# A change to a kernel

A Trainium2 kernel in raw Bass. Each change is traced through the code before it is run; then its result is given, and at the end why.

## The kernel

This version passes the check below. Parts that the changes do not touch are left out, as marked.

~~~python
from contextlib import ExitStack
import numpy as np
import concourse.bass as bass
from concourse import mybir
P = 128
F32 = mybir.dt.float32
F32R = mybir.dt.float32r
BF16 = mybir.dt.bfloat16
I32 = mybir.dt.int32
U32 = mybir.dt.uint32
ALU = mybir.AluOpType
ACT = mybir.ActivationFunctionType
AX = mybir.AxisListType
T, D = 2048, 256
KD = D // P
# ... lines 16 to 18 left out
PAD = 4
EPS = 1e-5
HA, HV, TAPS = 6, 64, 4
# ... lines 22 to 34 left out
def now(it, k=1, n=1):
    return (it + 1) * n + k
def before(it, k=1, n=1):
    return it * n + k
def build(nc, t, out):
    ctx = ExitStack()
    with ctx:
        def sb(name, shape, dt=F32):
            return ctx.enter_context(nc.sbuf_tensor(name, shape, dt))
        def sem(name):
            return ctx.enter_context(nc.semaphore(name))
# ... lines 46 to 50 left out
        xTh = sb("xTh", [P, KD, PAD + T], F32R)
        xTl = sb("xTl", [P, KD, PAD + T], F32R)
        xTf = sb("xTf", [P, KD, 2, CH])
        xn = sb("xn", [P, T // P, XW])
        stats = sb("stats", [P, TPC, 6])
# ... lines 56 to 58 left out
        minus_half = sb("minus_half", [P, 32])
        ident = sb("ident_sb", [P, P])
# ... lines 61 to 65 left out
        def xcols(it, t0=0, n=TPC):
# ... lines 67 to 105 left out
        def tail_pool(pool, tl, it):
# ... lines 107 to 110 left out
            pool.tensor_tensor(rstd[:], vareps[:], minus_half[:, 0:TPC], ALU.pow).then_inc(tl.rstd_ready, 1)
        def tail_pe(pe, tl, it):
            pe.wait_ge(tl.xn_ready, now(it + tl.turn0, TPC, TPC))
            for k in range(KD):
                for i in range(TPC):
                    last = pe.transpose(psY[:, k, i * P:(i + 1) * P], xn[:, it * TPC + i, k * P:(k + 1) * P], ident[:])
            last.then_inc(tl.xT_ready, 1)
        def tail_act(act, tl, it):
            act.wait_ge(tl.xT_ready, now(it + tl.turn0))
            act.activation(xTh[:, :, bass.ds(it * CH + tl.base, CH)], psY[:], ACT.Copy).then_inc(tl.xh_ready, 1)
        def tail_rows_act(act, tl, it):
            act.wait_ge(tl.xT_ready, now(it + tl.turn0))
            act.activation(xTf[:, :, it % 2], psY[:], ACT.Copy).then_inc(tl.xh_ready, 1)
# ... lines 124 to 126 left out
        recurrence(nc, t, x, xn, xTh, xTl, xTf, yT, psY, bank, t0, tl, credit, tail_stats_dve, tail_xn_dve, tail_split_dve,
                   tail_pool, tail_pe, tail_act, tail_rows_act, early_sem, ident, minus_half, m, consts_in, x_chunk)
        nc.clear_and_free_semaphores(early_sems)
        nc.all_engine_barrier()
        ffn_sems = {}
        stored = sem("stored")
        common = (x, xn, xTh, xTl, xTf, stats, meanvar, vareps, rstd, minus_half, bank, sem)
# ... lines 134 to 140 stand in the diff
    return [p // 32 if u == 0 else 4 + (p % 64) // 32 for p in range(P)]
def recurrence(nc, t, x, xn, xTh, xTl, xTf, yT, psY, bank, t0, tl, credit, tail_stats_dve, tail_xn_dve, tail_split_dve,
               tail_pool, tail_pe, tail_act, tail_rows_act, osem, ident, minus_half, m, consts_in, x_chunk):
    ctx = ExitStack()
    with ctx:
        def sb(name, shape, dt=F32):
            return ctx.enter_context(nc.sbuf_tensor(name, shape, dt))
        sem = osem
# ... lines 149 to 246 left out
        with nc.Block() as block:
            @block.sync
            def _(sp):
                def rows(c):
                    tiles = slice(c * TPC, (c + 1) * TPC)
# ... lines 252 to 271 left out
            def _(pe):
# ... lines 273 to 275 left out
                def angles(it, u):
# ... lines 277 to 279 left out
                    for j in range(TAPS):
                        for k in range(KD):
                            cols = bass.ds(it * CH + PAD - TAPS + 1 + j, CH)
                            for wt, xx in ((wfh, xTh), (wfl, xTh), (wfh, xTl)):
                                last = pe.matmul(psV[:, u], wt[:, k, j, u * P:(u + 1) * P], xx[:, k, cols],
# ... lines 285 to 288 left out
                def project(it, dst, wh, wl, c0, c1):
                    n = 0
                    for k in range(KD):
                        cols = bass.ds(it * CH + PAD, CH)
                        for wt, xx in ((wh, xTh), (wl, xTh), (wh, xTl)):
                            last = pe.matmul(dst, wt[:, k, c0:c1], xx[:, k, cols],
# ... lines 295 to 310 left out
                def betas(it):
                    pe.wait_ge(sgl_ready, now(it))
                    for u in range(UNITS):
                        pe.matmul(psB[:, u], sel[:, 2 + u], sgh[:], start=True, stop=False)
                        last = pe.matmul(psB[:, u], sel[:, 2 + u], sgl[:], start=False, stop=True)
                    last.then_inc(beta_ready, 1)
                def alphas(it):
                    pe.wait_ge(o2_ready, before(it, NOUT, NOUT))
                    for u in range(UNITS):
                        pe.matmul(psF[:, u], sel[:, u], sgh[:], start=True, stop=False)
                        last = pe.matmul(psF[:, u], sel[:, u], sgl[:], start=False, stop=True)
                    last.then_inc(alpha_ready, 1)
                def squares(it):
                    if it == 0:
                        pe.wait_ge(gate_in, 16 * len(gate_loads))
                    for g in range(GT):
                        pe.wait_ge(sq_ready, now(it, g + 1, GT))
                        for i in range(TPC):
                            last = pe.matmul(psB[:, 0, i * HA:(i + 1) * HA], sq[:, g, i * P:(i + 1) * P],
# ... lines 330 to 332 left out
                def rms_spread(it, u):
                    pe.wait_ge(rms_ready, now(it, u + 1, NRMS))
                    heads = (4, 5, 4, 5) if u else (0, 1, 2, 3)
                    for i in range(TPC):
                        for j, h in enumerate(heads):
                            last = pe.matmul(psF[32 * j:32 * (j + 1), u, i * P:(i + 1) * P],
# ... lines 339 to 341 left out
                def project_out(it):
# ... lines 343 to 346 left out
                    for i in range(TPC):
                        for g in range(GT):
                            last = pe.matmul(yT[:, i * D:(i + 1) * D], sq[:, g, i * P:(i + 1) * P], wof[:, g],
                                             start=g == 0, stop=g == GT - 1)
                    last.then_inc(tl.y_ready, 1)
                def project_out_by_head(it, g):
                    pe.wait_ge(o2_ready, now(it, g // 2 + 1, NOUT))
                    for i in range(TPC):
                        last = pe.matmul(yT[:, i * D:(i + 1) * D], sq[:, g, i * P:(i + 1) * P], wof[:, g],
# ... lines 356 to 744 left out
        def sb(name, shape, dt=F32):
            return octx.enter_context(nc.sbuf_tensor("f_" + name, shape, dt))
# ... lines 747 to 760 left out
        self.both = sb("both", [P, NE, TPC], BF16)
# ... lines 762 to 779 left out
        self.back = nc.dram_tensor("back", (2 * 2 * T, D), F32, kind="Internal").ap()
# ... lines 781 to 823 left out
XW = 272
FILLS = 8
NGRP = T // P // TPC
PART = (17, 22)
NG = sum(PART)
YB = 4
# ... lines 830 to 838 left out
    earlier = ORDER[:ORDER.index((kind, i))]
# ... lines 840 to 846 left out
def tile_no(turn, j):
    return turn * NG + j
def uses(n, i, ring):
    return (n - 1 - i) // ring + 1 if n > i else 0
# ... lines 851 to 857 left out
        mm = pe.matmul(dst[:, 0:NE], xT[:, k, b // TPC % 2, b % TPC * P:(b % TPC + 1) * P], m.r_raw[:, k], start=k == 0, stop=k == KD - 1)
# ... lines 859 to 878 left out
        mm = pe.matmul(dst[:, NE * TPC:COUNTS], m.ones[:], m.both[:, :, i], start=i == 0, stop=i == TPC - 1, skip_group_check=True)
# ... lines 880 to 885 left out
        self.dve, self.m, self.turn, self.g, self.n = dve, m, turn, g, 0
# ... lines 887 to 949 left out
class Table:
    def __init__(self, dve, m, turn, part):
        self.dve, self.m, self.turn, self.part, self.n = dve, m, turn, part, 0
# ... lines 953 to 956 left out
    def tiles(self):
        dve, m = self.dve, self.m
        half = P / 2 - 0.5
        self.step(dve.tensor_tensor(m.cnt[:], m.next[:], m.first_row[:], ALU.subtract))
        self.step(dve.tensor_scalar(m.tiles_e[:], m.cnt[:], half if self.part else -half, 1.0 / P, ALU.add, ALU.mult))
        self.step(dve.tensor_scalar(m.tiles_e[:], m.tiles_e[:], MAGIC, -MAGIC, ALU.add, ALU.add))
        if self.part:
            self.step(dve.tensor_copy(m.next[:], m.first_row[:]))
            self.step(dve.tensor_tensor(m.tiles_e[:], m.tiles_e[:], m.done[:], ALU.subtract))
            self.step(dve.tensor_tensor(m.weight[:, 0:NE - 1], m.done[:, 0:NE - 1], m.done[:, 1:NE], ALU.subtract))
            self.step(dve.tensor_copy(m.weight[:, NE - 1:NE], m.done[:, NE - 1:NE]))
            self.step(dve.tensor_tensor(m.weight[:], m.weight[:], m.tiles_e[:], ALU.add))
# ... lines 969 to 1007 left out
def experts(nc, m, x, xn, xTh, xTl, xTf, stats, meanvar, vareps, rstd, minus_half, bank, osem, sems, ident, last, lead=None,
            out=None, stored=None):
    G, G0 = NG, PART[0]
# ... lines 1011 to 1014 left out
    turn = int(last)
    g3 = NGRP - 1
    ctx = ExitStack()
    def sem(name):
        if name not in sems:
            sems[name] = osem("f_" + name)
        return sems[name]
    with ctx:
        def sb(name, shape, dt=F32):
            return ctx.enter_context(nc.sbuf_tensor(f"f{turn + 1}_{name}", shape, dt))
# ... lines 1025 to 1033 left out
        back = sb("back", [P, NGRP, 2, TPC, D]) if last else None
# ... lines 1035 to 1040 left out
        dn_done, y_done = sem("dn"), sem("y")
        aimed = sem("aimed")
        y_out = [sem(f"y_out{i}") for i in range(YB)]
        back_in = [[sem(f"back_in{g}{e}") for e in range(2)] for g in range(NGRP)]
        mix_done, x_new = sem("mix"), sem("x_new")
        def tiles(j):
            return tile_no(turn, j)
# ... lines 1048 to 1050 left out
        with nc.Block() as block:
            @block.sync
            def _(sp):
                def load(j):
# ... lines 1055 to 1061 left out
                    row = sp.value_load(m.row[0:1, j:j + 1], min_val=0, max_val=NE * T - P)
# ... lines 1063 to 1066 left out
                def bring(g):
                    if g == 0:
                        for r in range(YB):
                            sp.wait_ge(y_out[r], 16 * uses(tile_no(turn, G), r, YB))
                    for e in range(2):
                        r0 = (2 * turn + e) * T + g * TPC * P
                        sp.dma_start(back[:, g, e], m.back[r0:r0 + TPC * P].rearrange("(b p) d -> p b d", p=P))\
                          .then_inc(back_in[g][e], 16)
                for s in range(-3, STEPS):
                    if 0 <= s + 3 < G:
# ... lines 1077 to 1082 stand in the diff
                    for g in range(NGRP):
                        sp.wait_ge(mix_done, g + 1)
# ... lines 1085 to 1088 left out
            def _(pool):
                def send_back(j):
                    g = tiles(j)
                    pool.wait_ge(y_done, g + 1)
                    pool.wait_ge(aimed, 3 * (g + 1))
                    pool.indirect_dma_start(m.back, bass.IndirectOffsetOnAxis(target[:, g % AR:g % AR + 1], 0),
                                            yout[:, g % YB], None, bounds_check=2 * 2 * T - 1, oob_is_err=False).then_inc(y_out[g % YB], 16)
                for j in range(G):
                    send_back(j)
                    if 0 <= j - SEND_AT < len(SENDS):
                        pool_scatter(pool, m, xn, turn, g3, *SENDS[j - SEND_AT])
                    if not last and j >= LEAD_FROM and j % 2 == 0 and (j - LEAD_FROM) // 2 < lead["pads"]:
                        lead["pad"](pool, (j - LEAD_FROM) // 2)
                def first_rows(g):
                    pool.wait_ge(back_in[g][0], 16)
                    pool.tensor_tensor(xgrp(g), xgrp(g), back[:, g, 0].rearrange("p b d -> p (b d)"), ALU.add).then_inc(x_new, 1)
                if last:
# ... lines 1106 to 1112 stand in the diff
                    g = tiles(j)
                    pe.wait_ge(x_in[g % XB], 16 * (g // XB + 1))
                    pe.wait_ge(xt_done, g)
                    for k in range(KD):
                        mm = pe.transpose(psX[:, k * P:(k + 1) * P], xin[:, g % XB, k * P:(k + 1) * P], ident[:])
                    mm.then_inc(tx_done, 1)
                offset = {}
                def gate_up(j):
                    g = tiles(j)
# ... lines 1122 to 1141 left out
                def down(j):
# ... lines 1143 to 1147 left out
                    if g >= 2:
                        pe.wait_ge(y_done, g - 1)
# ... lines 1150 to 1155 left out
                for s in range(STEPS):
                    if s < G:
# ... lines 1158 to 1160 left out
                    if 0 <= s - 1 < G:
                        hid_transposed(s - 1)
                    if s + 1 < G:
# ... lines 1164 to 1169 stand in the diff
                    g = tiles(j)
                    act.wait_ge(tx_done, g + 1)
                    if g >= 2:
                        act.wait_ge(gu_done, g - 1)
                    act.activation(xt[:, g % 2], psX[:, 0:D], ACT.Copy).then_inc(xt_done, 1)
                def silu(j):
                    g = tiles(j)
# ... lines 1177 to 1180 left out
                def y_copy(j):
                    g = tiles(j)
                    act.wait_ge(dn_done, g + 1)
                    act.wait_ge(aimed, 3 * g + 2)
                    if g >= YB:
                        act.wait_ge(y_out[g % YB], 16 * (g // YB))
                    act.activation(yout[:, g % YB], psY[:, g % 2, 0:D], ACT.Copy, scale=share[:, g % AR:g % AR + 1])\
                       .then_inc(y_done, 1)
                x_out(0)
                for s in range(STEPS):
                    if s < G:
                        silu(s)
                    if s + 1 < G:
                        x_out(s + 1)
                    if 0 <= s - 2 < G:
# ... lines 1196 to 1201 stand in the diff
                    g, r = tiles(j), tiles(j) % AR
                    row = xin[:, g % XB]
# ... lines 1204 to 1206 left out
                    if g >= AR:
                        dve.wait_ge(y_done, g - AR + 1)
                        dve.wait_ge(y_out[g % YB], 16 * (g // YB - 1))
# ... lines 1210 to 1212 left out
                    dve.scalar_tensor_tensor(share[:, r:r + 1], second[:, r:r + 1], row[:, X_TANH:X_TANH + 1],
                                             row[:, X_SHARE:X_SHARE + 1], ALU.mult, ALU.add).then_inc(aimed, 1)
                    dve.scalar_tensor_tensor(target[:, r:r + 1], second[:, r:r + 1], float(T),
                                             row[:, X_TOKEN:X_TOKEN + 1], ALU.mult, ALU.add).then_inc(aimed, 1)
                def hidden(j):
# ... lines 1218 to 1221 left out
                    dve.tensor_tensor(hid[:, g % 2], act_g[:, g % 2], psG[:, g % 2, FH:2 * FH], ALU.mult).then_inc(hid_done, 1)
# ... lines 1223 to 1228 left out
                def second_rows(g):
                    dve.wait_ge(back_in[g][1], 16)
                    dve.wait_ge(x_new, g + 1)
                    dve.tensor_tensor(xgrp(g), xgrp(g), back[:, g, 1].rearrange("p b d -> p (b d)"), ALU.add).then_inc(mix_done, 1)
# ... lines 1233 to 1236 left out
                for s in range(STEPS):
                    if s < G:
                        hidden(s)
                    if 0 <= s - 1 < G:
                        hidden_out(s - 1)
                    if s < G:
# ... lines 1243 to 1246 left out
                    if s == RANKS_AT + 1:
                        group.difference()
                        group.payload(xn)
                    if s == RANKS_AT + 4:
                        table.tiles()
                    if s == RANKS_AT + 5:
# ... lines 1253 to 1258 stand in the diff
def host_inputs(a):
    ev = np.arange(HV // 2) * 2
# ... lines 1261 to 1305 left out
def attention(nc, t, routing, x, xn, xTh, xTl, xTf, stats, meanvar, vareps, rstd, minus_half, bank, sem, ident):
    NB = T // P
    NHC = NB // 2
    RING = 6
# ... lines 1310 to 1317 left out
    if True:
        def sb(name, shape, dt=F32):
            return ctx.enter_context(nc.sbuf_tensor("b_" + name, shape, dt))
# ... lines 1321 to 1333 left out
        QS = sb("QS", [P, SLOTS, RING * P], F32R)
        KS = sb("KS", [P, SLOTS, RING * P], F32R)
# ... lines 1336 to 1383 left out
        def ring(n):
            return slice((n % RING) * P, (n % RING + 1) * P)
        def ring2(hc):
# ... lines 1387 to 1393 stand in the diff
        psU = [psY, psX]
        u_in = [[sem(f"u_in{r}{e}") for e in range(2)] for r in range(BR)]
        u_zero, u_first, u_mixed = sem("u_zero"), sem("u_first"), sem("u_mixed")
# ... lines 1397 to 1402 stand in the diff
        PROJ = {}
        for hc in range(1, NHC):
            PROJ[2 * hc - 2, 0] = ("lat", hc)
# ... lines 1406 to 1421 left out
        def stack_q(sp, hc):
            sp.wait_ge(ql_done, hc + 1)
            if hc < RING // 2:
                sp.wait_ge(q_pads, 2 * (hc + 1))
            if hc >= 3:
                sp.wait_ge(t_ready, quad(2 * hc - 5, NQUAD))
            for half in range(2):
                for blk, src in enumerate((qh, ql, qh)):
                    rows = slice(64 * half + blk, 64 * half + STK, 3)
                    sp.dma_start(QS[rows, :, ring2(hc)].bitcast(F32),
                                 src[64 * half:64 * half + 64].bitcast(F32)).then_inc(q_in[hc % 2], 16)
        def stack_k(sp, hc):
            sp.wait_ge(kl_done, hc + 1)
            if hc < RING // 2:
                sp.wait_ge(k_pads, 2 * (hc + 1))
            if hc >= 3:
                sp.wait_ge(t_ready, quad(2 * hc - 4, NQUAD))
            for half in range(2):
                for blk, src in enumerate((kh, kh, kl)):
                    rows = slice(64 * half + blk, 64 * half + STK, 3)
                    sp.dma_start(KS[rows, :, ring2(hc)].bitcast(F32),
                                 src[64 * half:64 * half + 64].bitcast(F32)).then_inc(k_in[hc % 2], 16)
# ... lines 1444 to 1453 left out
        def project_task(pe, what, hc):
# ... lines 1455 to 1506 left out
        def first_queries(pe, g):
            pe.wait_ge(wl_done, 2)
            mm = project(pe, landing("q", 0)[:, g * 2 * P:(g + 1) * 2 * P], "bq", g * P, (g + 1) * P, 0)
            if g == KD - 1:
                mm.then_inc(q_ready, 1)
        def high_task(act, what, hc):
            if what == "lat":
                act.wait_ge(lat_ready, hc + 1)
                if hc > 0:
                    act.wait_ge(v_ready, hc)
                act.activation(lath[:], psJ[0:LAT, 0:2 * P], ACT.Copy).then_inc(lath_done, 1)
            elif what == "q":
                act.wait_ge(q_ready, hc + 1)
                if hc > 0:
                    act.wait_ge(q_in[(hc - 1) % 2], halves(hc - 1))
                act.activation(qh[:].rearrange("p k c -> p (k c)"), landing(what, hc), ACT.Copy).then_inc(qh_done, 1)
            elif what == "k":
                act.wait_ge(k_ready, hc + 1)
                if hc > 0:
                    act.wait_ge(k_in[(hc - 1) % 2], halves(hc - 1))
                act.activation(kh[:].rearrange("p k c -> p (k c)"), psJ, ACT.Copy).then_inc(kh_done, 1)
            else:
                act.wait_ge(v_ready, hc + 1)
                if hc == 0:
                    act.wait_ge(v_ones, 1)
                if hc >= 3:
                    act.wait_ge(pv_done, quad(2 * hc - 4, NQUAD))
                r = 2 * hc % RING
                act.activation(V[:, r:r + 2, :, 0:HD],
                               landing(what, hc).rearrange("p (j h d) -> p j h d", j=2, d=HD), ACT.Copy).then_inc(v_done, 1)
        def low_task(dve, what, hc):
            if what == "lat":
                dve.wait_ge(lath_done, hc + 1)
                dve.tensor_tensor(latl[:], psJ[0:LAT, 0:2 * P], lath[:].bitcast(F32), ALU.subtract).then_inc(latl_done, 1)
            elif what == "q":
                dve.wait_ge(qh_done, hc + 1)
                dve.tensor_tensor(ql[:].rearrange("p k c -> p (k c)"), landing(what, hc),
                                  qh[:].rearrange("p k c -> p (k c)").bitcast(F32), ALU.subtract).then_inc(ql_done, 1)
            elif what == "k":
                dve.wait_ge(kh_done, hc + 1)
                dve.tensor_tensor(kl[:].rearrange("p k c -> p (k c)"), psJ,
                                  kh[:].rearrange("p k c -> p (k c)").bitcast(F32), ALU.subtract).then_inc(kl_done, 1)
        def load_weights(sp):
# ... lines 1550 to 1561 left out
        pads = [(QS, 0.0, q_pads), (KS, 1.0, k_pads)]
        pads = [(dst, r, hc, value, signal) for hc in range(RING // 2) for dst, value, signal in pads for r in (32, 96)]
        def pad(pool, i):
            dst, r, hc, value, signal = pads[i]
            pool.memset(dst[r:r + 32, :, ring2(hc)].bitcast(F32), value).then_inc(signal, 1)
        def padded(pool):
            for _, signal in ((QS, q_pads), (KS, k_pads)):
                pool.wait_ge(signal, 2 * (RING // 2))
        def weights_high(act):
            for i, n in enumerate(shapes):
                act.wait_ge(w_in[n], 16)
                act.activation(wh[n][:], raw[n], ACT.Copy).then_inc(wh_done, 1)
        def weights_low(dve):
            for i, n in enumerate(shapes):
                dve.wait_ge(wh_done, i + 1)
                dve.tensor_tensor(wl[n][:], raw[n], wh[n][:].bitcast(F32), ALU.subtract).then_inc(wl_done, 1)
            dve.wait_ge(wl_done, 5)
        def masks(dve):
            dve.memset(V[:], 1.0).then_inc(v_ones, 1)
            dve.memset(KP[:].bitcast(F32), 0.0).then_inc(kp_zero, 1)
            dve.memset(KPT[:].bitcast(F32), 0.0).then_inc(kp_zero, 1)
            dve.memset(VP[:], 0.0).then_inc(vp_zero, 1)
            dve.wait_ge(mask_in, 32)
# ... lines 1585 to 1592 stand in the diff
        prob = sb("prob", [P, 2, 2, 2 * 2 * P])
        pp = sb("pp", [P, 2 * P])
# ... lines 1595 to 1608 stand in the diff
                def max_rows(n):
                    sp.wait_ge(nmt_done, n + 1)
                    for half in range(2):
# ... lines 1612 to 1634 stand in the diff
                        max_rows(n - 1)
                    hc = n // 2 + 1
                    if hc < NHC and n % 2 == 0:
                        stack_q(sp, hc)
                        stack_k(sp, hc)
                    if n == NB - 1:
                        sp.wait_ge(v_done, NHC)
                        for hc in (NHC - 2, NHC - 1):
                            sp.wait_ge(q_in[hc % 2], halves(hc))
                            sp.wait_ge(k_in[hc % 2], halves(hc))
                        m.load_down(sp)
# ... lines 1646 to 1668 stand in the diff
                    r = 64 * half
                    pool.tensor_copy(KP[r:r + STK, :, half * PERSIST:(half + 1) * PERSIST],
# ... lines 1671 to 1677 left out
                def rstd_of(b):
                    pool.wait_ge(mv_done, b + 1)
                    pool.tensor_scalar(vareps[:, 0:1], meanvar[:, 0, 1:2], EPS, None, ALU.add).then_inc(ve_done, 1)
                    pool.wait_ge(ve_done, b + 1)
                    pool.wait_ge(xn_done, b)
                    pool.tensor_tensor(rstd[:, 0:1], vareps[:, 0:1], minus_half[:, 0:1], ALU.pow).then_inc(rstd_done, 1)
# ... lines 1684 to 1691 left out
                for n in range(PERIODS):
                    b = n - LEAD
                    for u in range(NSTEP):
                        if 0 <= b < NB and u >= 1:
                            keep(b, u - 1)
                        if (n, u) in SEND:
                            pool_scatter(pool, m, xn, 1, *SEND[n, u])
# ... lines 1699 to 1707 stand in the diff
                    if u == 0:
                        if n % 2 == 0:
# ... lines 1710 to 1841 left out
                def tail_transposed(b):
# ... lines 1843 to 1846 left out
                    if hc < NHC:
# ... lines 1848 to 1852 left out
                    if 0 <= b - 1 < ROUTED_BLOCKS - 1:
                        pe_block_logits(pe, m, xTf, b - 1, psJ[:, 2 * P:3 * P])
# ... lines 1855 to 1876 stand in the diff
                    for u in range(NSTEP):
# ... lines 1878 to 1902 left out
                            values(b, u - 2)
# ... lines 1904 to 1910 stand in the diff
                            pe.wait_ge(xh_done, ROUTED_BLOCKS)
                            pe.wait_ge(nmt_done, min(n, NB))
                            pe_block_logits(pe, m, xTf, ROUTED_BLOCKS - 1, psJ[:, 2 * P:3 * P])
                        if (n, u) in RANKS:
                            if n // 2 + 1 < NHC:
# ... lines 1916 to 1919 left out
            def _(act):
# ... lines 1921 to 1931 left out
                def expo_persist(b):
                    act.wait_ge(tp_ready, b)
                    act.wait_ge(vp_done, b)
                    act.activation(pp[:], psT[:, 0, 0:2 * P], ACT.Exp, scale=SCALE).then_inc(ep_done, 1)
                def values_out(b):
# ... lines 1937 to 1939 left out
                    act.activation(OT[:], psO, ACT.Copy).then_inc(ot_done, 1)
                def max_out(n):
# ... lines 1942 to 1944 left out
                    act.activation(nmT[:, n % 2], psJ[0:HB, 0:P], ACT.Copy).then_inc(nmt_done, 1)
                def out_high(b):
# ... lines 1947 to 1949 left out
                    act.activation(oTh[:].rearrange("p k c -> p (k c)"), psY[:, 0:D], ACT.Copy).then_inc(oh_done, 1)
                def tail_high(b):
                    act.wait_ge(xT_ready, b + 1)
                    if 0 <= b - 1 < ROUTED_BLOCKS - 1:
# ... lines 1954 to 1979 stand in the diff
                    for u in range(NSTEP):
# ... lines 1981 to 1986 left out
                            values_out(b - 1)
# ... lines 1988 to 1999 stand in the diff
                            out_high(n - 3)
# ... lines 2001 to 2004 left out
                        if (n, u) in RATIOS:
                            act_tanh(act, m, xn, 1, RATIOS[n, u])
            @block.vector
            def _(dve):
# ... lines 2009 to 2016 left out
                def maxima_joined(n):
# ... lines 2018 to 2020 left out
                    if n == 0:
                        dve.tensor_scalar(nm[:, 0], mo[:].rearrange("p h s -> p (h s)"), -1.0, None, ALU.mult).then_inc(nm_done, 1)
# ... lines 2023 to 2031 left out
                def normalize(b):
# ... lines 2033 to 2037 left out
                    dve.tensor_tensor(on[:].rearrange("p (h d) -> p h d", d=HD), o_heads[:, :, 0:HD],
                                      rinv[:].unsqueeze(2).broadcast_to([P, HB, HD]), ALU.mult).then_inc(on_done, 1)
                def out_low(b):
                    dve.wait_ge(oh_done, b + 1)
                    dve.tensor_tensor(oTl[:].rearrange("p k c -> p (k c)"), psY[:, 0:D],
                                      oTh[:].rearrange("p k c -> p (k c)").bitcast(F32), ALU.subtract).then_inc(ol_done, 1)
                def add_and_stats(b):
                    dve.wait_ge(y_ready, b + 1)
                    dve.tensor_tensor(xblk(b), psY[:, D:2 * D], xblk(b), ALU.add).then_inc(x_new, 1)
                    dve.wait_ge(x_new, b + 1)
                    dve.bn_stats(stats[:, 0, :], xblk(b)).then_inc(st_done, 1)
# ... lines 2049 to 2051 left out
                    dve.bn_aggr(meanvar[:, 0, :], stats[:, 0, :]).then_inc(mv_done, 1)
                def tail_norm(b):
                    dve.wait_ge(rstd_done, b + 1)
                    if b > 0:
# ... lines 2056 to 2101 stand in the diff
                    b = n - LEAD
                    for u in range(NSTEP):
# ... lines 2104 to 2109 left out
                        if u == 0 and n % 2 == 0 and (n, 0) in PROJ:
                            low_task(dve, *PROJ[n, 0])
                        if u == 1 and n % 2 == 1 and (n, 0) in PROJ:
                            low_task(dve, *PROJ[n, 0])
# ... lines 2114 to 2120 left out
                        if u == 3 and (n, 2) in PROJ:
                            low_task(dve, *PROJ[n, 2])
                        if u == 4:
                            if 0 <= n - 3 < NB:
                                out_low(n - 3)
# ... lines 2126 to 2136 stand in the diff
                            group.compare()
# ... lines 2138 to 2142 left out
                        if (n, u) in WEIGH:
                            group.difference()
                            group.payload(xn)
                        if (n, u) == (17, 2):
                            table = Table(dve, m, 1, 0)
                            table.tiles()
# ... lines 2149 to 2173 left out
~~~

## The check

Each version is built for the chip and then run in the instruction-level simulator with its race detector on. The run must end, and the outputs must be finite and agree with the reference within bounds. A version can fail by a data race, a semaphore race, a deadlock, NaN or inf, wrong values, a read of memory that it has not written, or a refusal by the build. The simulator fills memory that was never written with NaN and refuses most reads of bytes that still belong to an earlier tile. The race detector takes semaphore waits and drains, with what follows from them, as order. Queue order serves between TensorE's matmuls and transposes, except in the row-tile case below; on another engine it does not order a compute instruction's write after an earlier compute instruction's read, whatever the distance. It also counts as data races, when nothing orders them, two engines on one PSUM bank and 32-partition quadrant, reads included; two matmuls from different row tiles of one tiling mode into one bank and quadrant; and two Pool instructions in which different Q7 cores both read or both write the same 16 partitions, the cores being counted from each operand's start partition. A wait on an engine's compute instruction covers its earlier compute instructions. Most reads of SBUF or PSUM bytes last written under another tensor's name are refused, padding included.

## Change 1, to the kernel above

~~~diff
--- before.py
+++ after.py
@@ -134,7 +134,7 @@
         m.down.close()
         lead, periods = attention(nc, t, m, *common, ident)
         experts(nc, m, *common, ffn_sems, ident, last=False, lead=lead)
-        periods(ffn_sems)
+        periods()
         experts(nc, m, *common, ffn_sems, ident, last=True, out=out, stored=stored)
         m.down.close()
 def heads_of_tile(u):
@@ -1077,6 +1077,10 @@
                         load(s + 3)
                     if s == LEAD_FROM and not last:
                         lead["load_weights"](sp)
+                if not last:
+                    for r in range(YB):
+                        sp.wait_ge(y_out[r], 16 * uses(tile_no(turn, G), r, YB))
+                    lead["sp"](sp)
                 if last:
                     for g in range(NGRP):
                         bring(g)
@@ -1106,7 +1110,7 @@
                     for g in range(NGRP):
                         first_rows(g)
                 else:
-                    lead["padded"](pool)
+                    lead["pool"](pool)
             @block.tensor
             def _(pe):
                 def x_transposed(j):
@@ -1164,6 +1168,9 @@
                         x_transposed(s + 1)
                     if 0 <= s - 2 < G:
                         down(s - 2)
+                if not last:
+                    pe.wait_ge(y_done, tiles(G))
+                    lead["pe"](pe)
             @block.scalar
             def _(act):
                 def x_out(j):
@@ -1196,6 +1203,8 @@
                         y_copy(s - 2)
                     if s == RANKS_AT + 2:
                         act_tanh(act, m, xn, turn, g3)
+                if not last:
+                    lead["act"](act)
             @block.vector
             def _(dve):
                 def aim(j):
@@ -1253,6 +1262,8 @@
                         table.experts()
                     if s == RANKS_AT + 6:
                         table.rows()
+                if not last:
+                    lead["dve"](dve)
                 if last:
                     for g in range(NGRP):
                         second_rows(g)
@@ -1387,7 +1398,7 @@
             return slice((2 * hc % RING) * P, (2 * hc % RING + 2) * P)
         def xblk(b):
             return x[:, b * D:(b + 1) * D]
-        BR = 4
+        BR = 5
         FIRST_PAIRS = 3
         PAIRS = {(0, 1): 3, (0, 3): 4, (1, 0): 5, (1, 3): 6, (2, 0): 7}
         back = routing.gu_as_pairs(BR)
@@ -1397,6 +1408,9 @@
         u_st, u_mean, u_neg, u_ve = sem("u_st"), sem("u_mean"), sem("u_neg"), sem("u_ve")
         u_rs, u_off = sem("u_rs"), sem("u_off")
         u_xn, u_xT, u_xh, u_xl = sem("u_xn"), sem("u_xT"), sem("u_xh"), sem("u_xl")
+        u_pooled = sem("u_pooled")
+        u_mv, u_var = sb("u_mv", [P, 2, 2, 2]), sb("u_var", [P, 2])
+        u_rstd, u_shift = sb("u_rstd", [P, 2, 2]), sb("u_shift", [P, 2, 2])
         NSTEP = NQUAD + 1
         PERIODS = NB + 4
         QUAD_AT = {0: 0, 1: 1, 3: 2, 4: 3}
@@ -1585,8 +1599,135 @@
             dve.tensor_copy(maskT[:], maskf).then_inc(masks_done, 1)
             dve.tensor_copy(eye[:], ident[:]).then_inc(masks_done, 1)
             dve.tensor_copy(eye8[:], ident[:, 0:PERSIST].unsqueeze(1).broadcast_to([P, HB // 2, PERSIST])).then_inc(masks_done, 1)
-        lead = dict(load_weights=load_weights, pad=pad, pads=len(pads), padded=padded)
-    def periods(ffn_sems):
+        def xpair(p):
+            return x[:, 2 * p * D:(2 * p + 2) * D]
+        def pair_cols(p):
+            return slice(2 * p * P, (2 * p + 2) * P)
+        def pair_turned(p):
+            return psU[p % 2].rearrange("p (k c) -> p k c", k=KD)
+        def pair_back(p, e):
+            return back[:, p % BR, e].rearrange("p b d -> p (b d)")
+        def bring(sp, p):
+            if p >= BR:
+                sp.wait_ge(u_mixed, p - BR + 1)
+            for e in range(2):
+                r0 = e * T + 2 * p * P
+                sp.dma_start(back[:, p % BR, e], m.back[r0:r0 + 2 * P].rearrange("(b p) d -> p b d", p=P))\
+                  .then_inc(u_in[p % BR][e], 16)
+        def pair_first(pool, p):
+            pool.wait_ge(u_in[p % BR][0], 16 * (p // BR + 1))
+            pool.tensor_tensor(xpair(p), xpair(p), pair_back(p, 0), ALU.add).then_inc(u_first, 1)
+        def pair_second(pool, p):
+            pool.wait_ge(u_first, p)
+            pool.wait_ge(u_in[p % BR][1], 16 * (p // BR + 1))
+            pool.tensor_tensor(xpair(p), xpair(p), pair_back(p, 1), ALU.add).then_inc(u_pooled, 1)
+        def pair_deviation(pool, p):
+            pool.wait_ge(u_mean, 2 * (p + 1))
+            pool.tensor_scalar(u_var[:], u_mv[:, p % 2, :, 1], EPS, None, ALU.add).then_inc(u_ve, 1)
+            pool.wait_ge(u_ve, p + 1)
+            if p >= 2:
+                pool.wait_ge(u_xn, 2 * (p - 1))
+            pool.tensor_tensor(u_rstd[:, p % 2], u_var[:], minus_half[:, 0:2], ALU.pow).then_inc(u_rs, 1)
+            pool.wait_ge(u_rs, p + 1)
+            pool.wait_ge(u_neg, p + 1)
+            pool.tensor_tensor(u_shift[:, p % 2], u_rstd[:, p % 2], u_mv[:, p % 2, :, 0], ALU.mult).then_inc(u_off, 1)
+        def pair_transposed(pe, p):
+            if p >= 2:
+                pe.wait_ge(u_xl, p - 1)
+            for i in range(2):
+                pe.wait_ge(u_xn, 2 * p + i + 1)
+                for k in range(KD):
+                    mm = pe.transpose(pair_turned(p)[:, k, i * P:(i + 1) * P], xn[:, 2 * p + i, k * P:(k + 1) * P], ident[:])
+            mm.then_inc(u_xT, 1)
+        def pair_norm(act, p):
+            act.wait_ge(u_off, p + 1)
+            for i in range(2):
+                act.activation(xn[:, 2 * p + i, 0:D], xblk(2 * p + i), ACT.Identity, bias=u_shift[:, p % 2, i:i + 1],
+                               scale=u_rstd[:, p % 2, i:i + 1]).then_inc(u_xn, 1)
+        def pair_high(act, p):
+            act.wait_ge(u_xT, p + 1)
+            act.activation(xTh[:, :, pair_cols(p)], pair_turned(p), ACT.Copy).then_inc(u_xh, 1)
+        def mixed(dve, p):
+            if p == 0:
+                dve.wait_ge(u_in[0][0], 16)
+                dve.tensor_tensor(xpair(0), xpair(0), pair_back(0, 0), ALU.add).then_inc(u_zero, 1)
+                dve.wait_ge(u_zero, 1)
+            else:
+                dve.wait_ge(u_first, p)
+            dve.wait_ge(u_in[p % BR][1], 16 * (p // BR + 1))
+            dve.tensor_tensor(xpair(p), xpair(p), pair_back(p, 1), ALU.add).then_inc(u_mixed, 1)
+        def pair_stats(dve, p):
+            if p <= FIRST_PAIRS:
+                dve.wait_ge(u_mixed, p + 1)
+            else:
+                dve.wait_ge(u_pooled, p - FIRST_PAIRS)
+            for i in range(2):
+                dve.bn_stats(stats[:, 2 * (p % 2) + i, :], xblk(2 * p + i)).then_inc(u_st, 1)
+            dve.wait_ge(u_st, 2 * (p + 1))
+            if p >= 2:
+                dve.wait_ge(u_off, p - 1)
+            for i in range(2):
+                dve.bn_aggr(u_mv[:, p % 2, i, :], stats[:, 2 * (p % 2) + i, :]).then_inc(u_mean, 1)
+            dve.wait_ge(u_mean, 2 * (p + 1))
+            dve.tensor_scalar(u_mv[:, p % 2, :, 0], u_mv[:, p % 2, :, 0], -1.0, None, ALU.mult).then_inc(u_neg, 1)
+        def pair_low(dve, p):
+            dve.wait_ge(u_xh, p + 1)
+            dve.tensor_tensor(xTl[:, :, pair_cols(p)], pair_turned(p), xTh[:, :, pair_cols(p)].bitcast(F32),
+                              ALU.subtract).then_inc(u_xl, 1)
+        def lead_sp(sp):
+            for p in range(NHC):
+                bring(sp, p)
+            stack_k(sp, 0)
+            stack_q(sp, 0)
+        def lead_pool(pool):
+            padded(pool)
+            for p in range(1, FIRST_PAIRS + 1):
+                pair_first(pool, p)
+                pair_deviation(pool, p - 1)
+            pair_first(pool, FIRST_PAIRS + 1)
+            pair_second(pool, FIRST_PAIRS + 1)
+            pair_deviation(pool, FIRST_PAIRS)
+        def lead_pe(pe):
+            pair_transposed(pe, 0)
+            project_task(pe, "lat", 0)
+            first_queries(pe, 0)
+            project_task(pe, "k", 0)
+            first_queries(pe, 1)
+            pair_transposed(pe, 1)
+            project_task(pe, "v", 0)
+            pair_transposed(pe, 2)
+        def lead_act(act):
+            weights_high(act)
+            pair_norm(act, 0)
+            pair_high(act, 0)
+            pair_norm(act, 1)
+            high_task(act, "lat", 0)
+            high_task(act, "k", 0)
+            high_task(act, "q", 0)
+            pair_high(act, 1)
+            pair_norm(act, 2)
+            high_task(act, "v", 0)
+            pair_high(act, 2)
+            pair_norm(act, 3)
+        def lead_dve(dve):
+            weights_low(dve)
+            masks(dve)
+            mixed(dve, 0)
+            pair_stats(dve, 0)
+            mixed(dve, 1)
+            pair_stats(dve, 1)
+            mixed(dve, 2)
+            pair_low(dve, 0)
+            mixed(dve, 3)
+            low_task(dve, "lat", 0)
+            pair_stats(dve, 2)
+            low_task(dve, "k", 0)
+            low_task(dve, "q", 0)
+            pair_low(dve, 1)
+            pair_stats(dve, 3)
+            pair_low(dve, 2)
+        lead = dict(load_weights=load_weights, pad=pad, pads=len(pads), sp=lead_sp, pool=lead_pool, pe=lead_pe, act=lead_act, dve=lead_dve)
+    def periods():
         early.close()
         routing.open_down(nc, 1)
         OT = sb("OT", [P, NQUAD * P])
@@ -1595,14 +1736,6 @@
         rinv = sb("rinv", [P, HB])
         on = sb("on", [P, D])
         oTh, oTl = sb("oTh", [P, KD, P], F32R), sb("oTl", [P, KD, P], F32R)
-        u_mv, u_var = sb("u_mv", [P, 2, 2, 2]), sb("u_var", [P, 2])
-        u_rstd, u_shift = sb("u_rstd", [P, 2, 2]), sb("u_shift", [P, 2, 2])
-        def xpair(p):
-            return x[:, 2 * p * D:(2 * p + 2) * D]
-        def pair_cols(p):
-            return slice(2 * p * P, (2 * p + 2) * P)
-        def pair_turned(p):
-            return psU[p % 2].rearrange("p (k c) -> p k c", k=KD)
         with nc.Block() as block:
             @block.sync
             def _(sp):
@@ -1612,23 +1745,6 @@
                         row = 64 * half + 3 * HD
                         sp.dma_start(QS[row:row + 1, :, ring(n)].bitcast(F32),
                                      nmT[half * SLOTS:(half + 1) * SLOTS, n % 2].bitcast(F32)).then_inc(nm_in[n % 2], 16)
-                def bring(p):
-                    if p >= BR:
-                        sp.wait_ge(u_mixed, p - BR + 1)
-                    for e in range(2):
-                        r0 = e * T + 2 * p * P
-                        sp.dma_start(back[:, p % BR, e], m.back[r0:r0 + 2 * P].rearrange("(b p) d -> p b d", p=P))\
-                          .then_inc(u_in[p % BR][e], 16)
-                for r in range(YB):
-                    sp.wait_ge(ffn_sems[f"y_out{r}"], 16 * uses(NG, r, YB))
-                for p in range(BR):
-                    bring(p)
-                for p in range(BR, FIRST_PAIRS + 2):
-                    bring(p)
-                stack_k(sp, 0)
-                stack_q(sp, 0)
-                for p in range(FIRST_PAIRS + 2, NHC):
-                    bring(p)
                 persistent_values(sp)
                 for n in range(PERIODS):
                     if 0 <= n - 1 < NB:
@@ -1646,23 +1762,6 @@
                         m.load_up(sp)
             @block.gpsimd
             def _(pool):
-                def first_rows(p):
-                    pool.wait_ge(u_in[p % BR][0], 16 * (p // BR + 1))
-                    pool.tensor_tensor(xpair(p), xpair(p), back[:, p % BR, 0].rearrange("p b d -> p (b d)"), ALU.add).then_inc(u_first, 1)
-                def pair_deviation(p):
-                    pool.wait_ge(u_mean, 2 * (p + 1))
-                    pool.tensor_scalar(u_var[:], u_mv[:, p % 2, :, 1], EPS, None, ALU.add).then_inc(u_ve, 1)
-                    pool.wait_ge(u_ve, p + 1)
-                    if p >= 2:
-                        pool.wait_ge(u_xn, 2 * (p - 1))
-                    pool.tensor_tensor(u_rstd[:, p % 2], u_var[:], minus_half[:, 0:2], ALU.pow).then_inc(u_rs, 1)
-                    pool.wait_ge(u_rs, p + 1)
-                    pool.wait_ge(u_neg, p + 1)
-                    pool.tensor_tensor(u_shift[:, p % 2], u_rstd[:, p % 2], u_mv[:, p % 2, :, 0], ALU.mult).then_inc(u_off, 1)
-                for p in range(1, FIRST_PAIRS + 2):
-                    first_rows(p)
-                    pair_deviation(p - 1)
-                pool.wait_ge(u_off, FIRST_PAIRS + 1)
                 pool.wait_ge(k_in[0], 96)
                 pool.wait_ge(kp_zero, 2)
                 for half in range(2):
@@ -1699,9 +1798,10 @@
                         if u == 1 and 0 <= n - 4 < NB:
                             rstd_of(n - 4)
                         if (n, u) in PAIRS and PAIRS[n, u] + 1 < NHC:
-                            pair_deviation(PAIRS[n, u] + 1)
+                            pair_deviation(pool, PAIRS[n, u] + 1)
                         if (n, u) in PAIRS and PAIRS[n, u] + 2 < NHC:
-                            first_rows(PAIRS[n, u] + 2)
+                            pair_first(pool, PAIRS[n, u] + 2)
+                            pair_second(pool, PAIRS[n, u] + 2)
             @block.tensor
             def _(pe):
                 def scores(n, u):
@@ -1855,22 +1955,6 @@
                     for k in range(KD):
                         mm = pe.transpose(psJ[:, k * P:(k + 1) * P], xn[:, b, k * P:(k + 1) * P], ident[:])
                     mm.then_inc(xT_ready, 1)
-                def pair_transposed(p):
-                    if p >= 2:
-                        pe.wait_ge(u_xl, p - 1)
-                    for i in range(2):
-                        pe.wait_ge(u_xn, 2 * p + i + 1)
-                        for k in range(KD):
-                            mm = pe.transpose(pair_turned(p)[:, k, i * P:(i + 1) * P], xn[:, 2 * p + i, k * P:(k + 1) * P], ident[:])
-                    mm.then_inc(u_xT, 1)
-                pair_transposed(0)
-                project_task(pe, "lat", 0)
-                first_queries(pe, 0)
-                project_task(pe, "k", 0)
-                first_queries(pe, 1)
-                pair_transposed(1)
-                project_task(pe, "v", 0)
-                pair_transposed(2)
                 pe.wait_ge(masks_done, 3)
                 for n in range(PERIODS):
                     b = n - LEAD
@@ -1904,7 +1988,7 @@
                         if (n, u) in PROJ:
                             project_task(pe, *PROJ[n, u])
                         if (n, u) in PAIRS:
-                            pair_transposed(PAIRS[n, u])
+                            pair_transposed(pe, PAIRS[n, u])
                         if u == 1 and 0 <= n - 1 < NB:
                             max_transposed(n - 1)
                         if (n, u) == LATE_LOGITS:
@@ -1954,26 +2038,6 @@
                         act_block_logits(act, m, b - 1, psJ[:, 2 * P:3 * P])
                     act.activation(xTf[:, :, b // TPC % 2, b % TPC * P:(b % TPC + 1) * P],
                                    psJ[:, 0:D].rearrange("p (k c) -> p k c", k=KD), ACT.Copy).then_inc(xh_done, 1)
-                def pair_norm(p):
-                    act.wait_ge(u_off, p + 1)
-                    for i in range(2):
-                        act.activation(xn[:, 2 * p + i, 0:D], xblk(2 * p + i), ACT.Identity, bias=u_shift[:, p % 2, i:i + 1],
-                                       scale=u_rstd[:, p % 2, i:i + 1]).then_inc(u_xn, 1)
-                def pair_high(p):
-                    act.wait_ge(u_xT, p + 1)
-                    act.activation(xTh[:, :, pair_cols(p)], pair_turned(p), ACT.Copy).then_inc(u_xh, 1)
-                weights_high(act)
-                pair_norm(0)
-                pair_high(0)
-                pair_norm(1)
-                high_task(act, "lat", 0)
-                high_task(act, "k", 0)
-                high_task(act, "q", 0)
-                pair_high(1)
-                pair_norm(2)
-                high_task(act, "v", 0)
-                pair_high(2)
-                pair_norm(3)
                 turned = None
                 for n in range(PERIODS):
                     b = n - LEAD
@@ -1988,12 +2052,12 @@
                         if u == 4 and 0 <= n - 4 < NB:
                             tail_high(n - 4)
                         if turned is not None and turned + 1 < NHC:
-                            pair_norm(turned + 1)
+                            pair_norm(act, turned + 1)
                         turned = PAIRS.get((n, u))
                         if (n, u) in PROJ:
                             high_task(act, *PROJ[n, u])
                         if turned is not None:
-                            pair_high(turned)
+                            pair_high(act, turned)
                         if u == 1 and 0 <= n - 1 < NB:
                             max_out(n - 1)
                         if u == 3 and 0 <= n - 3 < NB:
@@ -2056,46 +2120,6 @@
                         dve.wait_ge(xT_ready, b)
                     dve.tensor_scalar(xn[:, b, 0:D], xblk(b), meanvar[:, 0, 0:1], rstd[:, 0:1], ALU.subtract, ALU.mult)\
                        .then_inc(xn_done, 1)
-                def mixed(p):
-                    if p == 0:
-                        dve.wait_ge(u_in[0][0], 16)
-                        dve.tensor_tensor(xpair(0), xpair(0), back[:, 0, 0].rearrange("p b d -> p (b d)"), ALU.add).then_inc(u_zero, 1)
-                        dve.wait_ge(u_zero, 1)
-                    else:
-                        dve.wait_ge(u_first, p)
-                    dve.wait_ge(u_in[p % BR][1], 16 * (p // BR + 1))
-                    dve.tensor_tensor(xpair(p), xpair(p), back[:, p % BR, 1].rearrange("p b d -> p (b d)"), ALU.add).then_inc(u_mixed, 1)
-                def pair_stats(p):
-                    dve.wait_ge(u_mixed, p + 1)
-                    for i in range(2):
-                        dve.bn_stats(stats[:, 2 * (p % 2) + i, :], xblk(2 * p + i)).then_inc(u_st, 1)
-                    dve.wait_ge(u_st, 2 * (p + 1))
-                    if p >= 2:
-                        dve.wait_ge(u_off, p - 1)
-                    for i in range(2):
-                        dve.bn_aggr(u_mv[:, p % 2, i, :], stats[:, 2 * (p % 2) + i, :]).then_inc(u_mean, 1)
-                    dve.wait_ge(u_mean, 2 * (p + 1))
-                    dve.tensor_scalar(u_mv[:, p % 2, :, 0], u_mv[:, p % 2, :, 0], -1.0, None, ALU.mult).then_inc(u_neg, 1)
-                def pair_low(p):
-                    dve.wait_ge(u_xh, p + 1)
-                    dve.tensor_tensor(xTl[:, :, pair_cols(p)], pair_turned(p), xTh[:, :, pair_cols(p)].bitcast(F32),
-                                      ALU.subtract).then_inc(u_xl, 1)
-                weights_low(dve)
-                masks(dve)
-                mixed(0)
-                pair_stats(0)
-                mixed(1)
-                pair_stats(1)
-                pair_low(0)
-                mixed(2)
-                low_task(dve, "lat", 0)
-                pair_stats(2)
-                low_task(dve, "k", 0)
-                low_task(dve, "q", 0)
-                pair_low(1)
-                mixed(3)
-                pair_stats(3)
-                pair_low(2)
                 dve.memset(pp[:], 0.0).then_inc(pp_zero, 1)
                 turned = None
                 for n in range(PERIODS):
@@ -2126,11 +2150,10 @@
                             if (n, u) in PROJ:
                                 low_task(dve, *PROJ[n, u])
                         if turned is not None:
-                            pair_low(turned)
+                            pair_low(dve, turned)
                         turned = PAIRS.get((n, u))
                         if turned is not None and turned + 1 < NHC:
-                            mixed(turned + 1)
-                            pair_stats(turned + 1)
+                            pair_stats(dve, turned + 1)
                         if (n, u) in COMPARE:
                             group = Routing(dve, m, 1, COMPARE[n, u])
                             group.logits_taken()
~~~

### Trace

**Step 1, the hunks in order.**
- `periods()` loses its `ffn_sems` argument.
- Experts, SP: for `not last`, four `y_out[r]` waits, then `lead["sp"]`.
- Experts, Pool: `lead["padded"]` becomes `lead["pool"]`.
- Experts, PE: a wait on `y_done`, then `lead["pe"]`. ACT and DVE get `lead["act"]` and `lead["dve"]` after their step loops.
- `BR` goes from 4 to 5; it sizes `back` and `u_in`.
- New `u_pooled`; `u_mv`, `u_var`, `u_rstd`, `u_shift` are allocated earlier.
- Pair helpers move out of `periods`. New `pair_second`; `pair_stats` waits on `u_mixed` or `u_pooled`.
- `lead_*` functions hold the old prologue, with `mixed(2)` and `mixed(3)` earlier on DVE and all eight `bring` calls ahead of the stacks.
- `periods` drops its prologues and Pool's `u_off` wait. Pairs 5 to 7 get both additions on Pool.

**Step 2, y_out and the returned rows.** Does `bring` read `m.back` too early? In turn 0, `tile_no(0, 39)` is 39, and `uses(39, r, 4)` gives 10, 10, 10, 9. These are all increments of the four semaphores, each at 16. Waiting for the full count means that the scatter data has landed, as the Trainium skill's DMA page states. The rows `r0 = e * T + 2 * p * P` belong to turn 0. The DRAM order holds.

**Step 3, back over the gate-up storage.** `back = routing.gu_as_pairs(BR)` reuses weights that the experts' PE reads in this very block. The last `send_back` waits `y_done` 39, hence the last `y_copy`, hence `dn_done` 39, hence PE's last `down`, issued after every `gate_up`. So SP's waits order the overwrite after the weight reads. A slot is 2*2*256*4 = 4096 bytes, so five need 20 KiB. The size of the gate-up tensor and the body of `gu_as_pairs` are left out; whether a fifth slot fits cannot be decided from the printed lines.

**Step 4, ring of five.** Pairs 0 to 4 go to slots 0 to 4 without a wait. Pair 5 takes slot 0 after `u_mixed` 1, pair 6 slot 1 after 2, pair 7 slot 2 after 3. `mixed(p)` waits `u_first` p before its addition, so both halves have been read by then. Pair 5's readers wait for 16*(5//5+1) = 32, and its increments start only after the waits for 16 have been met. Slots 3 and 4 are never refilled, so the lack of a `u_mixed` for pair 4 does no harm.

**Step 5, a cycle between the lead streams?** Pool: first 1, deviation 0 (`u_mean` 2, `u_neg` 1), first 2, deviation 1 (`u_mean` 4), first 3, deviation 2 (`u_mean` 6, `u_xn` 2), first 4, second 4, deviation 3 (`u_mean` 8, `u_xn` 4).
DVE: mixed 0, stats 0, mixed 1 (`u_first` 1), stats 1, mixed 2 (`u_first` 2), low 0, mixed 3 (`u_first` 3), low lat, stats 2. `u_first` 2 needs deviation 0, which stats 0 feeds. `u_first` 3 needs deviation 1, fed by stats 1. Neither needs anything after mixed 3.
Low 0 needs `u_xh` 1, from ACT after PE's transposition of pair 0, which needs only `u_xn` 2. Stats 3 waits `u_off` 2, already possible. SP's bring 7 needs `u_mixed` 3, before the stacks. The streams move on.

**Step 6, u_first and u_pooled.** `pair_second(4)` waits `u_first` 4; firsts 1 to 4 give exactly that. Then `u_pooled` is 1, and `pair_stats(4)` waits 4-3 = 1. At (0, 1), PAIRS is 3: Pool runs deviation 4, then first and second 5 (`u_first` 5, `u_pooled` 2). At (0, 3): deviation 5, pair 6. At (1, 0): deviation 6, pair 7, `u_pooled` 4. At (1, 3): deviation 7, no further pair. DVE's stats 7 waits for 4. The counts agree.

**Step 7, Pool's two additions to one pair.** Both touch the same 128 partitions from the same start, and the second waits for the first's completion. ACT reads `xblk` only after `u_off`, a later Pool instruction whose completion covers the addition. DVE reads after `u_pooled`. No access to `x` is loose.

**Step 8, statistics buffers.** `stats` for pair 2 reuses pair 0's columns; DVE has waited `u_mean` 2, so the aggregation has read them. `u_mv` is rewritten after `u_off` p-1, which covers Pool's reads. `u_rstd` and `u_shift` are rewritten after `u_xn` 2(p-1), so ACT has finished with them. `u_var` has one copy: its reader for p is passed by `u_rs` before the next write.

**Step 9, PSUM against the experts' banks.** Can PE write attention's `psY` while an engine reads an expert bank? PE waits `y_done` 39, ACT's last copy. That covers ACT. The last copy waits `aimed` 3*38+2 and `dn_done`, whose chain passes through the last hidden tile on DVE, after its `psG` read. The printed routing work on DVE is at RANKS_AT offsets; the value and STEPS are left out, but the printed arrangement has that work inside the step loop. Nothing open is visible.

**Step 10, xn and xTh.** `pair_norm` writes `xn` tiles 0 to 7. The scatters in this block send group 3, tiles 12 to 15, and the results have returned by `y_out` anyway. Earlier groups fed the tiles that were loaded. ACT's write waits for `u_off`, downstream of SP's `y_out` waits through `u_in`. `xTh` has no printed reader in experts, since logits read the `xT` argument.

**Step 11, removed Pool wait.** `u_off` FIRST_PAIRS+1 stood before the KP copy; `k_in[0]` 96 and `kp_zero` 2 remain, and the block boundary comes before them. `kp_zero` comes from `masks`, now in the lead.

**Step 12, load_up over back.** SP reloads the gate-up weights at n == NB-1 after `v_done` 8. The value projection of pair 7 depends on its `xTh`, then `xn`, then `u_off` 8, a Pool instruction issued after second 7. Pool's reads of `back` are therefore covered even without `u_mixed`.

**Step 13, allocation.** The four moved tensors are 72 bytes per partition in all. Where `early` is opened relative to them is left out. Old `periods` also used `raw`, `wh` and `wl` after `early.close()`. The build question of step 3 stays the main unknown. All operands are SBUF on Pool, and the ACT and DVE forms are unchanged.

**Step 14, weighing.** No cycle, miscount or unordered access appears. The riskiest new access is `bring` overwriting gate-up storage inside the experts' block, closed by `sp.wait_ge(y_out[r], 16 * uses(tile_no(turn, G), r, YB))`. The remaining doubt is the capacity for a fifth slot, which would show as a build refusal. The forecast is a pass.

Verdict before the run: it passes the check (chance of passing: 75 in 100).

### Result

The version passed the check. It also gave the right result on a Trainium2 chip.

## Why change 1 passed

A near version failed with a data race:

~~~text
RaceCondition: Serialization hazard (Pool instruction with Q7 core 0 writing SBUF partitions 32-47 then Pool instruction with Q7 core 2 writing SBUF partitions 32-47): the earlier instruction is Pool instruction #124 and engine Pool is only synchronized with Pool instructions through #72 when the current instruction issues; two Q7 cores both reading, or both writing, the same 16 SBUF partitions at the same time can corrupt data and hang the Pool engine (seen on trn2 hardware). Make the Pool engine wait for the earlier instruction's completion before it issues the current one.
Earlier instruction:
[cut]
~~~

From that version to this one:

~~~diff
--- before.py
+++ after.py
@@ -1681,4 +1681,5 @@
             stack_q(sp, 0)
         def lead_pool(pool):
+            padded(pool)
             for p in range(1, FIRST_PAIRS + 1):
                 pair_first(pool, p)
@@ -1687,5 +1688,4 @@
             pair_second(pool, FIRST_PAIRS + 1)
             pair_deviation(pool, FIRST_PAIRS)
-            padded(pool)
         def lead_pe(pe):
             pair_transposed(pe, 0)
~~~

The easy place to break is the junction on Pool between the pad memsets and the pair arithmetic, now in one block. `pad` writes `dst[r:r + 32, ...]` with r 32 or 96. Cores are counted from the operand's start partition, so in the memset at 32, core 0 writes partitions 32-47. `pair_first` writes all 128 partitions from start 0, where core 2 writes 32-47. The check's rule and the message both count that as a hazard. The Trainium skill's GPSIMD page adds that consecutive Pool instructions are no barrier between cores.

Here `padded(pool)` opens `lead_pool`. It waits for 6 on each of `q_pads` and `k_pads`: twelve pads in all, 3 values of hc times 2 starts for each tensor. All memsets are complete before `pair_first(pool, 1)`.

The near version differs only in calling `padded(pool)` last. Its message reports core 0 then core 2, both writing 32-47, with Pool synchronized through #72 while the earlier instruction is #124. The message is cut and names no code; likely #124 is a pad memset at start 32 and the later one is `pair_first(pool, 1)`, whose `u_in` wait concerns a DMA and not the memsets. Before the change, `padded` closed the experts block, ahead of all pair arithmetic.

The trace in hindsight. The forecast was right, but no step reached the deciding place. Step 1 noted `lead["padded"]` becoming `lead["pool"]`, and nothing afterwards looked at the pad memsets or at `padded(pool)`. Step 7 compared only the two additions to one pair.

Step 4 is false where it says "`mixed(p)` waits `u_first` p before its addition": `mixed(0)` waits `u_zero` 1 after adding the first half itself. The slot order stands.

Step 3 left the fifth slot open, and the pass settles that it builds. Step 9 rested on left-out offsets and step 13 on the unseen opening of `early`. Step 10's tiles 12 to 15 assume a TPC that is not printed. Step 11 relied on the block boundary to replace the removed `u_off` wait; the run showed no fault there.

To carry over. When Pool work on all 128 partitions is moved into a block where Pool also issues memsets starting at partition 32 or 96, map the cores from each operand's start and check that Pool waits for those memsets' completion before the first full-width instruction.
